# A change to a kernel

A Trainium2 kernel in raw Bass. Each change is traced through the code before it is run; then its result is given, and at the end why.

## The inputs

From the reference program:

~~~python
kernel_name = 'mk_adaln_attn_ffn_d1_seqx_r8_9f5fc6'
~~~

The reference program's inputs, by name, type and shape:

~~~text
x: float32 [8, 128, 128]
itok_B_0_2: int32 [8]
itok_B_0_8: int32 [8]
L0_cond_expert_wi: float32 [4, 128, 512]
L0_cond_expert_wo: float32 [4, 512, 128]
L0_cond_share_wi: float32 [3, 128, 512]
L0_cond_share_wo: float32 [3, 512, 128]
L0_cond_gate_vecs: float32 [3, 4]
L0_cond_gate_w1: float32 [512, 128]
L0_cond_gate_w2: float32 [128, 4]
L0_attn_Wq: float32 [128, 1024]
L0_attn_Wk: float32 [128, 1024]
L0_attn_Wv: float32 [128, 1024]
L0_attn_Wo: float32 [1024, 128]
L0_attn_bo: float32 [128]
L0_cond2_W1: float32 [10, 128, 32]
L0_cond2_b1: float32 [10, 32]
L0_cond2_W2: float32 [10, 32, 128]
L0_cond2_b2: float32 [10, 128]
L0_cond2_gamma: float32 [10, 128]
L0_cond2_beta: float32 [10, 128]
L0_ffn_ln1_w: float32 [128]
L0_ffn_c_attn_w: float32 [128, 384]
L0_ffn_c_proj_w: float32 [128, 128]
L0_ffn_ln2_w: float32 [128]
L0_ffn_router_w: float32 [128, 8]
L0_ffn_w1: float32 [128, 2048]
L0_ffn_w2: float32 [2048, 128]
~~~

## The kernel

This version passes the check below. Parts that the changes do not touch are left out, as marked.

~~~python
from contextlib import ExitStack
import concourse.bass as bass
from concourse import mybir
F32 = mybir.dt.float32
BF16 = mybir.dt.bfloat16
I32 = mybir.dt.int32
ALU = mybir.AluOpType
ACT = mybir.ActivationFunctionType
AX = mybir.AxisListType
P = 128
B = 8
D = 128
H = 16
HG = 4
NG = H // HG
NEG = -1.0e30
EPS = 1e-5
def build_program(nc, x, itype, ilang, exp_wi, exp_wo, sh_wi, sh_wo, gate_vecs, gate_w1, gate_w2,
                  wq, wk, wv, wo, bo, ad_w1, ad_b1, ad_w2, ad_b2, ad_gamma, ad_beta,
                  ln1_w, c_attn, c_proj, ln2_w, router_w, moe_w1, moe_w2, out):
    NT, E = gate_vecs.shape[0], exp_wi.shape[0]
    NS, FS = sh_wi.shape[0], sh_wi.shape[2]
    FC = FS // P
    A = ad_w1.shape[2]
    NE = router_w.shape[1]
    MC = moe_w1.shape[1] // NE // P
    DH1 = wq.shape[1] // H
    DH2 = D // H
    NCH = wq.shape[1] // P
    GB = 4
    GM = 2
    NP = 3
    with ExitStack() as ctx:
        def sb(name, shape, dt=F32):
            return ctx.enter_context(nc.sbuf_tensor(name, shape, dt))
        def sem(name):
            return ctx.enter_context(nc.semaphore(name))
        bank = [ctx.enter_context(nc.psum_tensor(f"bank{i}", [P, 512], F32)) for i in range(8)]
# ... lines 39 to 46 left out
        wq_s = sb("wq_s", [P, H * DH1])
        wk_s = sb("wk_s", [P, H * DH1])
        wv_s = sb("wv_s", [P, H * DH1])
        wo_s = sb("wo_s", [P, NCH, D])
# ... lines 51 to 66 left out
        ident = sb("ident", [P, P])
# ... lines 68 to 73 left out
        xbo = x_all
# ... lines 75 to 79 left out
        x2 = sb("x2", [P, B, D])
# ... lines 81 to 101 left out
        oT1 = sb("oT1", [P, NCH, P])
# ... lines 103 to 105 left out
        x3, xn, xg, yn, y_s, u2, zn, z_s = (eT[:, i] for i in range(B))
# ... lines 107 to 111 left out
        yT = sb("yT", [P, P])
# ... lines 113 to 117 left out
        q2_dram = [nc.dram_tensor(f"q2_dram{b}", [P, NP, P], BF16).ap() for b in range(B)]
        k2_dram = [nc.dram_tensor(f"k2_dram{b}", [NP, P, NP, P], BF16).ap() for b in range(B)]
# ... lines 120 to 133 left out
        ld_gate, ld_qkv, ld_wo, ld_ffn, ld_moe = sem("ld_gate"), sem("ld_qkv"), sem("ld_wo"), sem("ld_ffn"), sem("ld_moe")
# ... lines 135 to 141 left out
        shared_out, expert_out = sem("shared_out"), sem("expert_out")
        gate_mm, gate_relu, gate_q, gate_shift, gate_exp = (sem("gate_mm"), sem("gate_relu"), sem("gate_q"),
                                                            sem("gate_shift"), sem("gate_exp"))
        combined = sem("combined")
        proj_done, qv_evac, k_evac = sem("proj_done"), sem("qv_evac"), sem("k_evac")
        scores, negmax_done, exp_done, rinv_done, norm_done, pT_psum, pT_done, pv_done = (
            [sem(f"{name}{t}") for t in (1, 2)]
            for name in ("scores", "negmax_done", "exp_done", "rinv_done", "norm_done", "pT_psum", "pT_done", "pv_done"))
        oT_done, wo_done, x2_done = sem("oT_done"), sem("wo_done"), sem("x2_done")
        f1_mm, x2T_done, hA_done, x2b_done = sem("f1_mm"), sem("x2T_done"), sem("hA_done"), sem("x2b_done")
        var_done, rstd_done, y_done, yT_done = sem("var_done"), sem("rstd_done"), sem("y_done"), sem("yT_done")
# ... lines 153 to 155 left out
        oT2_done, out2_psum, u2_done, varz_done, rstdz_done = (sem("oT2_done"), sem("out2_psum"), sem("u2_done"),
                                                               sem("varz_done"), sem("rstdz_done"))
# ... lines 158 to 172 left out
        b_proj, b_adapt, b_score, b_probT, b_out1, b_out2 = bank[0], bank[1], bank[2:4], bank[4:6], bank[6], bank[7]
# ... lines 174 to 185 left out
        def at_step(s):
            return [e if 0 <= e < B else None for e in (s + 1, s, s - 1, s - 2, s - 4, s - 5, s - 6)]
        def hidden_bank(n):
            return bank[n % 4] if n < group_uses else (b_score[1], b_probT[1])[n % 2]
        def shared_bank(si):
            return bank[4 + si % 2] if si < NS else b_out2
        def picked_bank(b):
            return bank[6] if b < GB else b_adapt
# ... lines 194 to 200 left out
        def score2_bank(m):
            return b_score[1 if m < both_from else m % 2]
        def moe_bank(k):
            return b_proj if k < NE else (b_proj, b_adapt)[k % 2]
# ... lines 205 to 207 left out
        def hidden_moe(n):
            return (b_probT[0], b_score[0] if n < 4 else b_out1)[n % 2]
        def relu_sem(n):
            return relu_act if n % 2 == 0 else relu_dve
        def v2_heads(tile):
            per_group = tile[:, :].rearrange("p (g w) -> p g w", g=NG)[:, :, 0:P]
            return per_group.rearrange("p g (j c) -> p g j c", j=HG)[:, :, :, 0:DH2]
        block = ctx.enter_context(nc.Block())
        @block.sync
        def _(sp):
# ... lines 218 to 224 left out
            def load_experts(b):
                t = sp.value_load(idx[0:1, b:b + 1], min_val=0, max_val=E - 2)
                if b >= 3:
                    sp.wait_ge(down_done, picked_job[b - 3] + 1)
                sp.dma_start(ewi[b % 3][:, :, :], exp_wi[bass.ds(t, 2)].rearrange("e d f -> d e f")).then_inc(ld_exp[b % 3], 16)
                sp.dma_start(ewo[b % 3][:, :, :, :],
                             exp_wo[bass.ds(t, 2)].rearrange("e (c p) d -> p e c d", p=P)).then_inc(ld_exp[b % 3], 16)
            def load_adapter(b):
                n = sp.value_load(idx[0:1, B + b:B + b + 1], min_val=0, max_val=ad_w1.shape[0] - 1)
                s = b % 2
                if b >= 2:
                    sp.wait_ge(u_done, b - 1)
                row = lambda w: w[bass.ds(n, 1), :]
                sp.dma_start(aw1[s][:, :], ad_w1[bass.ds(n, 1)].rearrange("n h a -> (n h) a")).then_inc(ld_ad[s], 16)
                sp.dma_start(aw2[s][:, :], ad_w2[bass.ds(n, 1)].rearrange("n a h -> (n a) h")).then_inc(ld_ad[s], 16)
                sp.dma_start(ab1[s][:, :], row(ad_b1).rearrange("n a -> a n")).then_inc(ld_ad[s], 16)
                sp.dma_start(ab2[s][:, :], row(ad_b2).broadcast_to([P, D])).then_inc(ld_ad[s], 16)
                sp.dma_start(agam[s][:, :], row(ad_gamma).broadcast_to([P, D])).then_inc(ld_ad[s], 16)
                sp.dma_start(abet[s][:, :], row(ad_beta).broadcast_to([P, D])).then_inc(ld_ad[s], 16)
# ... lines 244 to 251 left out
            sp.dma_start(gw2[:, :], gate_w2).then_inc(ld_gate, 16)
            sp.dma_start(wq_s[:, :], wq).then_inc(ld_qkv, 16)
            sp.dma_start(wk_s[:, :], wk).then_inc(ld_qkv, 16)
            sp.dma_start(wv_s[:, :], wv).then_inc(ld_qkv, 16)
            load_experts(3)
            sp.dma_start(wo_s[:, :, :], wo.rearrange("(c p) d -> p c d", p=P)).then_inc(ld_wo, 16)
            for b in range(4, B):
                load_experts(b)
# ... lines 260 to 295 left out
        def _(pool):
            g = nc.gpsimd
            steps = [0]
            def link(ins):
                steps[0] += 1
                ins.then_inc(pool_chain, 1)
                pool.wait_ge(pool_chain, steps[0])
# ... lines 303 to 305 left out
            pool.wait_ge(id_done, 1)
            g.tensor_copy(ident_bf[:, :], ident[:, :]).then_inc(const_done, 1)
            g.memset(ones[:, :], 1.0).then_inc(const_done, 1)
            g.memset(minus_half[:, :], -0.5).then_inc(const_done, 1)
# ... lines 310 to 319 left out
            pool.wait_ge(ld_xb, 16)
            pool.wait_ge(ld_wo, 32)
            pool.wait_ge(xT_psum, B)
            g.tensor_tensor(xbo[:, :, :], x_all[:, :, :], bo_bc[:, :].unsqueeze(1).broadcast_to([P, B, D]),
                            ALU.add).then_inc(xbo_done, 1)
            def normalise(t, b, gr_):
                heads = slice(gr_ * HG, (gr_ + 1) * HG)
                part = prob[t][b % 2][:, heads, :]
                pool.wait_ge(rinv_done[t], NG * b + gr_ + 1)
                g.tensor_tensor(part, part, rinv[t][b % 2][:, heads].unsqueeze(2).broadcast_to([P, HG, P]),
                                ALU.mult).then_inc(norm_done[t], 1)
            def power(k, ready, count, done):
                pool.wait_ge(ready, count)
                g.tensor_tensor(rstd[:, k:k + 1], veps[:, k:k + 1], minus_half[:, :], ALU.pow).then_inc(done, 1)
            def split(a):
                q_and_k = pieces[a % 2][:, 0:2 * NP, :].rearrange("p (c i) t -> p c i t", c=2)
                pool.wait_ge(qk_done, a + 1)
                if a >= 2:
                    pool.wait_ge(pack_out, 64 * (a - 1))
                link(g.tensor_copy(q_and_k[:, :, 0, :], qk2[a % 2][:, :, :]))
                link(g.tensor_tensor(residue[:, :, :], qk2[a % 2][:, :, :], q_and_k[:, :, 0, :], ALU.subtract))
                link(g.tensor_copy(q_and_k[:, :, 1, :], residue[:, :, :]))
                g.tensor_tensor(q_and_k[:, :, 2, :], residue[:, :, :], q_and_k[:, :, 1, :], ALU.subtract).then_inc(split_done, 1)
                g.tensor_copy(pieces[a % 2][:, 2 * NP:3 * NP - 1, :],
                              pieces[a % 2][:, NP:2 * NP - 1, :]).then_inc(split_done, 1)
            for step in range(n_steps):
# ... lines 346 to 349 left out
                if a is not None:
                    pool.wait_ge(x2_done, a + 1)
                    pool.wait_ge(ld_ad[a % 2], 96 * (a // 2 + 1))
                    if a >= 1:
                        pool.wait_ge(var_done, 2 * a - 1)
                    g.tensor_tensor(x2b[:, :], x2[:, a, :], ab2[a % 2][:, :], ALU.add).then_inc(x2b_done, 1)
                for gr_ in range(NG):
                    if n1 is not None:
# ... lines 358 to 364 left out
                if c2 is not None:
                    power(2, varz_done, c2 + 1, rstdz_done)
                    g.tensor_tensor(acc[:, c2, :], u2[:, :], x2[:, c2, :], ALU.add).then_inc(acc_init, 1)
        @block.tensor
        def _(pe):
            mm = nc.tensor.matmul
            pe.wait_ge(id_done, 1)
            for b in range(B):
                pe.wait_ge(ld_x if b < GB else ld_xb, 16)
                nc.tensor.transpose(bank[6 + b // GB][:, (b % GB) * P:(b % GB + 1) * P], x_all[:, b, :],
                                    ident[:, :]).then_inc(xT_psum, 1)
            def up(k):
                job = jobs[k]
# ... lines 378 to 385 left out
                for j in range(uses[k]):
# ... lines 387 to 391 left out
                    elif n >= 4:
                        pe.wait_ge(relu_sem(n), (n - (4 if n < group_uses else 2)) // 2 + 1)
                    if job[0] == "shared":
                        last = mm(hidden_bank(n)[:, :], swi[:, i, j * P:(j + 1) * P],
# ... lines 396 to 401 left out
            def down(k):
                job = jobs[k]
                if job[0] == "shared":
                    _, grp, i = job
                    si = grp * NS + i
                    if si >= 2:
                        pe.wait_ge(shared_out, si - 1 if si < NS else si)
                    for c in range(FC):
                        n = first_use[k] + c
# ... lines 411 to 413 left out
                else:
                    b = job[1]
                    if b:
                        pe.wait_ge(expert_out, b)
                    else:
                        pe.wait_ge(xT_done, 2)
# ... lines 420 to 427 left out
            def gate_in(grp):
                entries = slice(grp * GB, (grp + 1) * GB)
                pe.wait_ge(ld_gate, 32)
                pe.wait_ge(shared_out, NS * (grp + 1))
                pe.wait_ge(expert_out, GB * (grp + 1))
                pe.wait_ge(xT_done, 2)
                parts = [eT[:, entries, 0]] + [sT[:, i, entries, 0] for i in range(NS)]
                for j, part in enumerate(parts):
                    last = mm(gate_bank[grp][:, 0:GB], gw1[:, j, :], part, start=(j == 0), stop=(j == NS))
                last.then_inc(gate_mm, 1)
            def gate_out(grp):
                pe.wait_ge(gate_q, grp + 1)
                pe.wait_ge(const_done, 4 + NE)
                mm(gate_bank[grp][:, GB:GB + GB * 4], ones[:, :], gq[:, :, :], start=True, stop=True).then_inc(gate_mm, 1)
            for k in range(group_jobs):
                up(k)
                if k:
                    down(k - 1)
            down(group_jobs - 1)
            gate_in(0)
            up(group_jobs)
            gate_out(0)
            up(group_jobs + 1)
            down(group_jobs)
            def project(b, j):
                pe.wait_ge(ld_qkv, 48)
                pe.wait_ge(combined, b + 1)
                if j == 0 and b:
                    pe.wait_ge(qv_evac, 4 * b)
                elif j in (1, 2):
                    pe.wait_ge(qv_evac, 4 * b + j)
                elif j in (3, 4):
                    pe.wait_ge(k_evac, 2 * b + j - 2)
                elif j == 5:
                    pe.wait_ge(qv_evac, 4 * b + 3)
                half = j % 2
                if j < 4:
                    w = wq_s if j < 2 else wk_s
                    for c in range(4):
                        ch = 4 * half + c
                        last = mm(b_proj[:, c * P:(c + 1) * P], w[:, ch * P:(ch + 1) * P], cT[:, b, :],
                                  start=True, stop=True)
                else:
                    last = mm(b_proj[:, :], cT[:, b, :], wv_s[:, half * 512:(half + 1) * 512], start=True, stop=True)
                last.then_inc(proj_done, 1)
            def free_scores(t, m):
                if m:
                    pe.wait_ge(exp_done[t], m)
            def score1(b, g):
                free_scores(0, b * NG + g)
                pe.wait_ge(qv_evac, 4 * b + 1 + g // 2)
                pe.wait_ge(k_evac, 2 * b + 1 + g // 2)
                for c in range(2):
                    ch = 2 * g + c
                    last = mm(b_score[0][:, c * 256:(c + 1) * 256], q1[b % 2][:, ch, :],
                              k1[b % 2][:, ch, :, :], start=True, stop=True)
                last.then_inc(scores[0], 1)
            def transpose_probs(t, b, g):
                m = b * NG + g
                pe.wait_ge(norm_done[t], m + 1)
                if m:
                    pe.wait_ge(pT_done[t], m)
                if t == 0 and m == (B - 1) * NG:
                    pe.wait_ge(gelu_done, 3)
                for h in range(HG):
                    last = nc.tensor.transpose(b_probT[t][:, h * P:(h + 1) * P],
                                               prob[t][b % 2][:, g * HG + h, :], ident[:, :])
                last.then_inc(pT_psum[t], 1)
            def values1(b, g):
                m = b * NG + g
                if g == 0 and b:
                    pe.wait_ge(x2_done, b)
                if g == 2:
                    pe.wait_ge(oT_done, 2 * b + 1)
                pe.wait_ge(qv_evac, 4 * b + 4)
                pe.wait_ge(pT_done[0], m + 1)
                for h in range(HG):
                    head = g * HG + h
                    ch, odd = divmod(head, 2)
                    last = mm(b_out1[odd * DH1:(odd + 1) * DH1, (ch % 4) * P:(ch % 4 + 1) * P],
                              v1[b % 2][:, head * DH1:(head + 1) * DH1], probT[0][m % 2][:, h, :],
                              start=True, stop=True)
                last.then_inc(pv_done[0], 1)
            def output1(b):
                pe.wait_ge(ld_wo, 32)
                pe.wait_ge(oT_done, 2 * b + 2)
                for c in range(NCH):
                    last = mm(b_out1[:, 0:D], oT1[:, c, :], wo_s[:, c, :], start=(c == 0), stop=(c == NCH - 1))
                last.then_inc(wo_done, 1)
            def adapter_transpose(a):
                pe.wait_ge(x2_done, a + 1)
                if a:
                    pe.wait_ge(qk_done, a)
                    pe.wait_ge(v_done, a)
                nc.tensor.transpose(b_adapt[:, 0:P], x2[:, a, :], ident[:, :]).then_inc(f1_mm, 1)
            def adapter_in(a):
                pe.wait_ge(ld_ad[a % 2], 96 * (a // 2 + 1))
                pe.wait_ge(x2T_done, a + 1)
                mm(b_adapt[0:A, 128:256], aw1[a % 2][:, :], x2T[:, :], start=True, stop=True).then_inc(f1_mm, 1)
            def adapter_out(a):
                pe.wait_ge(hA_done, a + 1)
                mm(b_adapt[:, 256:384], hA[:, :], aw2[a % 2][:, :], start=True, stop=True).then_inc(f1_mm, 1)
            def y_transpose(a):
                pe.wait_ge(y_done, a + 1)
                nc.tensor.transpose(b_adapt[:, 384:512], y_s[:, :], ident[:, :]).then_inc(f1_mm, 1)
            def project2(a):
                pe.wait_ge(ca_done, 1)
                pe.wait_ge(yT_done, a + 1)
                mm(b_adapt[:, 0:P], ca_s[:, 0:D], yT[:, :], start=True, stop=True)
                mm(b_adapt[:, P:2 * P], ca_s[:, D:2 * D], yT[:, :], start=True, stop=True)
                mm(b_adapt[:, 2 * P:3 * P], yT[:, :], ca_s[:, 2 * D:3 * D], start=True, stop=True).then_inc(f1_mm, 1)
            def score2(b, g):
                m = b * NG + g
                if m < both_from:
                    free_scores(1, m)
                elif m == both_from:
                    pe.wait_ge(gelu_done, 4)
                else:
                    pe.wait_ge(exp_done[1], m - 1)
                into = score2_bank(m)
                pe.wait_ge(ld_pack[b % 2], 96 * (b // 2 + 1))
                mm(into[:, :], ident_bf[:, :], causal[:, :, :], start=True, stop=False)
                for j in range(HG):
                    head = NG * j + g
                    last = mm(into[:, j * P:(j + 1) * P], q2p[b % 2][:, head, :], k2p[b % 2][:, head, :],
                              start=False, stop=(j == HG - 1))
                last.then_inc(scores[1], 1)
            def values2(b, g):
                m = b * NG + g
                if g == 0 and b:
                    pe.wait_ge(u2_done, b)
                pe.wait_ge(v_done, b + 1)
                pe.wait_ge(pT_done[1], m + 1)
                for j in range(HG):
                    cols = slice(32 * j, 32 * (j + 1))
                    last = mm(b_out2[cols, 0:P], v2[b % 4][:, g * P + 32 * j:g * P + 32 * (j + 1)],
                              probT[1][m % 2][:, j, :], start=(g == 0), stop=(g == NG - 1))
                last.then_inc(pv_done[1], 1)
            def output2(b):
                pe.wait_ge(oT2_done, b + 1)
                if b:
                    pe.wait_ge(zT_done, b)
                if b and b % GM == 0:
                    pe.wait_ge(lg_done, b // GM)
                mm(b_out2[:, 128:256], oT2[:, :], cp_s[:, :], start=True, stop=True).then_inc(out2_psum, 1)
            def z_transpose(b):
                pe.wait_ge(z_done, b + 1)
                if b + 1 < B:
                    pe.wait_ge(oT2_done, b + 2)
                nc.tensor.transpose(b_out2[:, 256:384], z_s[:, :], ident[:, :]).then_inc(zT_psum, 1)
            def router(grp):
                pe.wait_ge(zT_done, GM * (grp + 1))
                for bb in range(GM):
                    last = mm(b_out2[:, 384 + bb * NE:384 + (bb + 1) * NE], zT[:, grp * GM + bb, :], rw_s[:, :],
                              start=True, stop=True)
                last.then_inc(lg_psum, 1)
            def moe_in(n):
                g, e = divmod(n, NE)
                if n == 0:
                    pe.wait_ge(ld_moe, 32)
                    pe.wait_ge(pT_done[0], (B - 1) * NG)
                elif n == 1:
                    pe.wait_ge(exp_done[0], B * NG)
                elif n == 4:
                    pe.wait_ge(pT_done[0], B * NG)
                elif n == 5:
                    pe.wait_ge(x2_done, B)
                if e == 0:
                    pe.wait_ge(zT_done, GM * (g + 1))
                if n >= 2:
                    pe.wait_ge(gelu_done, n - 1)
                for c in range(MC):
                    last = mm(hidden_moe(n)[:, c * GM * P:(c + 1) * GM * P], mw1[:, (e * MC + c) * P:(e * MC + c + 1) * P],
                              zT[:, g * GM:(g + 1) * GM, :], start=True, stop=True)
                last.then_inc(moe_up, 1)
            def moe_out(k):
                e = k % NE
                if k == 0:
                    pe.wait_ge(qv_evac, 4 * B)
                elif k <= NE:
                    pe.wait_ge(moe_acc, k)
                elif k == NE + 1:
                    pe.wait_ge(qk_done, B)
                    pe.wait_ge(v_done, B)
                else:
                    pe.wait_ge(moe_acc, k - 1)
                pe.wait_ge(gelu_done, k + 1)
                for bb in range(GM):
                    for c in range(MC):
                        last = mm(moe_bank(k)[:, bb * P:(bb + 1) * P],
                                  hM[k % 4][:, (c * GM + bb) * P:(c * GM + bb + 1) * P], mw2[:, e * MC + c, :],
                                  start=(c == 0), stop=(c == MC - 1))
# ... lines 620 to 626 left out
            def moe(step, place):
                for n in chunks_at.get((step, place), ()):
                    moe_in(n)
                for k in units_at.get((step, place), ()):
                    moe_out(k)
            for step in range(n_steps):
# ... lines 633 to 635 left out
                for g in range(NG):
# ... lines 637 to 641 left out
                    if a is not None and g == 0:
                        adapter_transpose(a)
                    if pn is not None:
                        project(pn, g)
                    if c1 is not None and g:
                        values1(c1, g - 1)
                    if slot in up_in_slot:
                        up(up_in_slot[slot])
                    if slot in down_in_slot:
                        down(down_in_slot[slot])
                    if step == 2 and g == 0:
                        gate_out(1)
                    if c2 is not None:
                        transpose_probs(1, c2, g)
                    if n2 is not None:
                        score2(n2, g)
                    if a is not None and g == 0:
                        adapter_in(a)
                    if a is not None and g == 1:
                        adapter_out(a)
                    if c2 is not None and g:
                        values2(c2, g - 1)
                    moe(step, g)
                if c1 is not None:
                    values1(c1, NG - 1)
                if c2 is not None:
                    values2(c2, NG - 1)
                if pn is not None:
                    project(pn, 4)
                if a is not None:
                    y_transpose(a)
                if c1 is not None:
                    output1(c1)
                moe(step, "a")
                if r is not None:
                    z_transpose(r)
                if a is not None:
                    project2(a)
                if pn is not None:
                    project(pn, 5)
                moe(step, "b")
                if r is not None and r % GM == GM - 1:
                    router(r // GM)
                moe(step, "c")
                if c2 is not None:
                    output2(c2)
                moe(step, "d")
            moe_in(last_group)
            for k in range(last_group, n_units):
                if k + 1 < n_units:
                    moe_in(k + 1)
                moe_out(k)
        @block.scalar
        def _(act):
            a_ = nc.scalar.activation
            act.dma_start(idx_bc[:, :], itype.rearrange("(o b) -> o b", o=1).broadcast_to([P, B])).then_inc(ld_bc, 16)
            act.dma_start(gv[:, :, :], gate_vecs.rearrange("(o t) e -> o t e", o=1).broadcast_to([P, NT, E])).then_inc(ld_bc, 16)
            act.dma_start(bo_bc[:, :], bo.rearrange("(o d) -> o d", o=1).broadcast_to([P, D])).then_inc(ld_wo, 16)
            act.wait_ge(gv_done, 1)
            a_(gv[:, :, :], gv[:, :, :], ACT.Exp, scale=10.0).then_inc(gv_exp, 1)
            def relu(n):
                act.wait_ge(up_done, n + 1)
                if n >= 8:
                    act.wait_ge(down_done, job_of[n - 8] + 1)
                a_(hid[n % 8][:, :], hidden_bank(n)[:, :], ACT.Relu).then_inc(relu_act, 1)
            def shared_evac(k):
                _, grp, i = jobs[k]
                act.wait_ge(down_done, k + 1)
                a_(sT[:, i, grp * GB:(grp + 1) * GB, :], shared_bank(grp * NS + i)[:, :],
                   ACT.Copy).then_inc(shared_out, 1)
            def gate_relu_of(grp):
                act.wait_ge(gate_mm, 2 * grp + 1)
                if grp:
                    act.wait_ge(gate_q, grp)
                a_(gr[:, :], gate_bank[grp][:, 0:GB], ACT.Relu).then_inc(gate_relu, 1)
            def gate_exp_of(grp):
                part = slice(grp * GB, (grp + 1) * GB)
                act.wait_ge(gate_shift, grp + 1)
                a_(gl[:, part, :], gl[:, part, :], ACT.Exp).then_inc(gate_exp, 1)
            def relus(k):
                for n in range(first_use[k], first_use[k] + uses[k]):
                    if n % 2 == 0:
                        relu(n)
            def job_out(k):
                if jobs[k][0] == "shared":
                    shared_evac(k)
# ... lines 728 to 737 left out
            def exponentials(t, b, g):
                m = b * NG + g
                act.wait_ge(negmax_done[t], m + 1)
                if m >= 2 * NG:
                    act.wait_ge(pT_psum[t], m - 2 * NG + 1)
                for h in range(HG):
                    head = g * HG + h
                    shown = (score2_bank(m) if t else b_score[0])[:, h * P:(h + 1) * P]
                    last = a_(prob[t][b % 2][:, head, :], shown, ACT.Exp,
                              bias=negmax[t][b % 2][:, head:head + 1], accum_out=rowsum[t][b % 2][:, head:head + 1])
                last.then_inc(exp_done[t], 1)
            def evac_probs(t, b, g):
                m = b * NG + g
                act.wait_ge(pT_psum[t], m + 1)
                if m >= 2:
                    act.wait_ge(pv_done[t], m - 1)
                a_(probT[t][m % 2][:, :, :], b_probT[t][:, :], ACT.Copy).then_inc(pT_done[t], 1)
            def evac_q(b, half):
                act.wait_ge(proj_done, 6 * b + 1 + half)
                if b >= 2:
                    act.wait_ge(scores[0], NG * (b - 1))
                a_(q1[b % 2][:, 4 * half:4 * half + 4, :], b_proj[:, :], ACT.Copy,
                   scale=float(DH1) ** -0.5).then_inc(qv_evac, 1)
            def evac_v(b, half):
                act.wait_ge(proj_done, 6 * b + 5 + half)
                if b >= 2:
                    act.wait_ge(pv_done[0], NG * (b - 1))
                a_(v1[b % 2][:, half * 512:(half + 1) * 512], b_proj[:, :], ACT.Copy).then_inc(qv_evac, 1)
            def gelu(n):
                act.wait_ge(moe_up, n + 1)
                if n >= 4:
                    act.wait_ge(moe_down, n - 3)
                a_(hM[n % 4][:, :], hidden_moe(n)[:, :], ACT.Gelu).then_inc(gelu_done, 1)
            def router_exp(grp):
                part = slice(grp * GM, (grp + 1) * GM)
                act.wait_ge(r_shift, grp + 1)
                a_(r_c[:, part, :], r_a[:, part, :], ACT.Exp).then_inc(r_exp, 1)
            for j in range(6):
                if j < 2:
                    evac_q(0, j)
                elif j >= 4:
                    evac_v(0, j - 4)
                if j in up_in_projection:
                    relus(up_in_projection[j])
                if j in down_in_projection:
                    job_out(down_in_projection[j])
            for step in range(n_steps):
                pn, n1, c1, a, n2, c2, r = at_step(step)
                if step == 2:
                    gate_relu_of(1)
                if step in weights_at:
                    router_exp(weights_at[step])
                for g in range(NG):
                    slot = NG * step + g
                    if c1 is not None:
                        evac_probs(0, c1, g)
                    if n1 is not None:
                        exponentials(0, n1, g)
                    if pn is not None and g < 2:
                        evac_q(pn, g)
                    if c2 is not None:
                        evac_probs(1, c2, g)
                    if slot in up_in_slot:
                        relus(up_in_slot[slot])
                    if slot in down_in_slot:
                        job_out(down_in_slot[slot])
                    if step == 2 and g == 0:
                        gate_exp_of(1)
                    if n2 is not None:
                        exponentials(1, n2, g)
                    if a is not None and g == 0:
                        act.wait_ge(f1_mm, 5 * a + 2)
                        a_(hA[:, :], b_adapt[0:A, 128:256], ACT.Relu, bias=ab1[a % 2][:, :]).then_inc(hA_done, 1)
                    for n in chunks_at.get((step, g), ()):
                        gelu(n)
                if pn is not None:
                    evac_v(pn, 0)
                    evac_v(pn, 1)
                for place in "abcd":
                    for n in chunks_at.get((step, place), ()):
# ... lines 818 to 822 left out
        def _(dve):
            v = nc.vector
            steps = [0]
            def link(ins):
                steps[0] += 1
                ins.then_inc(dve_chain, 1)
                dve.wait_ge(dve_chain, steps[0])
            def bc(ap, n):
                return ap.unsqueeze(len(ap.shape)).broadcast_to(list(ap.shape) + [n])
# ... lines 832 to 835 left out
            for half in range(2):
                dve.wait_ge(xT_psum, GB * (half + 1))
                v.tensor_copy(xT[:, half * GB:(half + 1) * GB, :], bank[6 + half][:, :]).then_inc(xT_done, 1)
            dve.wait_ge(gv_exp, 1)
            link(v.tensor_reduce(gvm[:, :], gv[:, :, :], AX.X, ALU.add))
# ... lines 841 to 853 left out
            def relu(n):
                dve.wait_ge(up_done, n + 1)
                if n >= 8:
                    dve.wait_ge(down_done, job_of[n - 8] + 1)
                v.tensor_scalar(hid[n % 8][:, :], hidden_bank(n)[:, :], 0.0, None, ALU.max).then_inc(relu_dve, 1)
            def gate_products(grp):
                dve.wait_ge(gate_relu, grp + 1)
                if grp:
                    dve.wait_ge(gate_mm, 2 * grp)
                v.tensor_tensor(gq[:, :, :], bc(gr[:, :], 4), gw2[:, :].unsqueeze(1).broadcast_to([P, GB, 4]),
                                ALU.mult).then_inc(gate_q, 1)
            def gate_max(grp):
                part = slice(grp * GB, (grp + 1) * GB)
                dve.wait_ge(gate_mm, 2 * grp + 2)
                logits = gate_bank[grp][:, GB:GB + GB * 4].rearrange("p (b j) -> p b j", j=4)
                link(v.tensor_reduce(gm[:, part], logits, AX.X, ALU.max))
                v.tensor_tensor(gl[:, part, :], logits, bc(gm[:, part], 4), ALU.subtract).then_inc(gate_shift, 1)
            def gate_norm(grp):
                part = slice(grp * GB, (grp + 1) * GB)
                dve.wait_ge(gate_exp, grp + 1)
                link(v.tensor_reduce(gm[:, part], gl[:, part, :], AX.X, ALU.add))
                link(v.reciprocal(gm[:, part], gm[:, part]))
                link(v.tensor_tensor(gl[:, part, :], gl[:, part, :], bc(gm[:, part], 4), ALU.mult))
            def combine(b):
                grp = b // GB
                dve.wait_ge(expert_out, GB * (grp + 1))
                dve.wait_ge(shared_out, NS * (grp + 1))
                link(v.tensor_scalar(cT[:, b, :], eT[:, b, :], gl[:, b, 0:1], None, ALU.mult))
                for i in range(NS):
                    ins = v.scalar_tensor_tensor(cT[:, b, :], sT[:, i, b, :], gl[:, b, i + 1:i + 2], cT[:, b, :],
                                                 op0=ALU.mult, op1=ALU.add)
                    if i < NS - 1:
                        link(ins)
                ins.then_inc(combined, 1)
            def relus(k):
                for n in range(first_use[k], first_use[k] + uses[k]):
                    if n % 2:
                        relu(n)
            def job_out(k):
                if jobs[k][0] == "picked":
                    b = jobs[k][1]
                    dve.wait_ge(down_done, k + 1)
                    v.tensor_copy(eT[:, b, :], picked_bank(b)[:, 0:P]).then_inc(expert_out, 1)
            for k in range(group_jobs):
                relus(k)
# ... lines 899 to 909 left out
            def rowmax(t, b, g):
                m = NG * b + g
                dve.wait_ge(scores[t], m + 1)
                shown = score2_bank(m) if t else b_score[0]
                v.tensor_reduce(negmax[t][b % 2][:, g * HG:(g + 1) * HG],
                                shown[:, :].rearrange("p (h k) -> p h k", h=HG), AX.X, ALU.max,
                                negate=True).then_inc(negmax_done[t], 1)
            def inverse(t, b, g):
                dve.wait_ge(exp_done[t], NG * b + g + 1)
                v.reciprocal(rinv[t][b % 2][:, g * HG:(g + 1) * HG],
                             rowsum[t][b % 2][:, g * HG:(g + 1) * HG]).then_inc(rinv_done[t], 1)
            def evac_k(b, half):
                dve.wait_ge(pad_done, 2)
                dve.wait_ge(proj_done, 6 * b + 3 + half)
                if b >= 2:
                    dve.wait_ge(scores[0], NG * (b - 1))
                for odd in range(2):
                    rows = slice(odd * DH1, (odd + 1) * DH1)
                    last = v.tensor_copy(k1[b % 2][rows, 4 * half:4 * half + 4, odd, :],
                                         b_proj[rows, :].rearrange("p (c k) -> p c k", c=4))
                last.then_inc(k_evac, 1)
            def evac_o(b, half):
                dve.wait_ge(pv_done[0], NG * b + 2 * half + 2)
                if b:
                    dve.wait_ge(wo_done, b)
                v.tensor_copy(oT1[:, 4 * half:4 * half + 4, :], b_out1[:, :]).then_inc(oT_done, 1)
            def variance(k, src, done):
                link(v.bn_stats(stat[:, k, :], src))
                link(v.bn_aggr(mv[:, k, :], stat[:, k, :]))
                v.tensor_scalar(veps[:, k:k + 1], mv[:, k, 1:2], EPS, None, ALU.add).then_inc(done, 1)
            def standardise(k, dst, src):
                link(v.tensor_scalar(dst, src, mv[:, k, 0:1], rstd[:, k:k + 1], ALU.subtract, ALU.mult))
            def router_shift(grp):
                part = slice(grp * GM, (grp + 1) * GM)
                dve.wait_ge(lg_psum, grp + 1)
                v.tensor_copy(lg[:, part, :], b_out2[:, 384:384 + GM * NE]).then_inc(lg_done, 1)
                dve.wait_ge(lg_done, grp + 1)
                link(v.tensor_reduce(r_m[:, part], lg[:, part, :], AX.X, ALU.max))
                v.tensor_tensor(r_a[:, part, :], lg[:, part, :], bc(r_m[:, part], NE), ALU.subtract).then_inc(r_shift, 1)
# ... lines 949 to 952 left out
                def pick(dst):
                    link(v.tensor_tensor(b_, lg_, bc(m_, NE), ALU.is_equal))
                    link(v.tensor_tensor(b_, b_, rk, ALU.mult))
                    link(v.tensor_reduce(m_, b_, AX.X, ALU.max))
                    link(v.tensor_tensor(dst, rk, bc(m_, NE), ALU.is_equal))
# ... lines 958 to 962 left out
            def router_weights(grp):
                part = slice(grp * GM, (grp + 1) * GM)
                w_, m_ = wtok[:, part, :], r_m[:, part]
                dve.wait_ge(r_exp, grp + 1)
                link(v.tensor_tensor(w_, r_c[:, part, :], oh1[:, part, :], ALU.mult))
                link(v.tensor_reduce(m_, w_, AX.X, ALU.add))
                link(v.reciprocal(m_, m_))
                link(v.tensor_tensor(w_, w_, bc(m_, NE), ALU.mult))
            def moe_add(k):
                g, e = divmod(k, NE)
                if e == 0:
                    dve.wait_ge(acc_init, GM * (g + 1))
                dve.wait_ge(moe_down, k + 1)
                if e:
                    dve.wait_ge(moe_acc, k)
                for bb in range(GM):
                    b = g * GM + bb
                    last = v.scalar_tensor_tensor(acc[:, b, :], moe_bank(k)[:, bb * P:(bb + 1) * P],
                                                  wtok[:, b, e:e + 1], acc[:, b, :], op0=ALU.mult, op1=ALU.add)
                last.then_inc(moe_acc, 1)
            def moe_adds(step, place):
                for k in units_at.get((step, place), ()):
                    moe_add(k)
            for j in range(6):
                if j in (2, 3):
                    evac_k(0, j - 2)
                if j in up_in_projection:
                    relus(up_in_projection[j])
                if j in down_in_projection:
                    job_out(down_in_projection[j])
            for b in range(2, GB):
                combine(b)
            for step in range(n_steps):
                pn, n1, c1, a, n2, c2, r = at_step(step)
                if step == 2:
                    gate_products(1)
                for g in range(NG):
                    slot = NG * step + g
                    if n1 is not None:
                        rowmax(0, n1, g)
                        if g:
                            inverse(0, n1, g - 1)
                    if a is not None and g == 0:
                        dve.wait_ge(f1_mm, 5 * a + 1)
                        v.tensor_copy(x2T[:, :], b_adapt[:, 0:P]).then_inc(x2T_done, 1)
                    if pn is not None and g >= 2:
                        evac_k(pn, g - 2)
                    if a is not None and g == 2:
                        dve.wait_ge(rstd_done, 2 * a + 1)
                        standardise(0, xn[:, :], x3[:, :])
                        link(v.tensor_tensor(xg[:, :], xn[:, :], agam[a % 2][:, :], ALU.mult))
                        v.tensor_tensor(u_all[:, a, :], xg[:, :], abet[a % 2][:, :], ALU.add).then_inc(u_done, 1)
                        dve.wait_ge(u_done, a + 1)
                        variance(1, u_all[:, a, :], var_done)
                    if slot in up_in_slot:
                        relus(up_in_slot[slot])
                    if slot in down_in_slot:
                        job_out(down_in_slot[slot])
                    if step == 2 and g == 0:
                        gate_max(1)
                        gate_norm(1)
# ... lines 1024 to 1027 left out
                    if slot in combine_in_slot:
                        combine(combine_in_slot[slot])
                    if c1 is not None and g == 2:
                        evac_o(c1, 0)
                    if a is not None and g == 1:
                        dve.wait_ge(f1_mm, 5 * a + 3)
                        dve.wait_ge(x2b_done, a + 1)
                        link(v.tensor_tensor(x3[:, :], b_adapt[:, 256:384], x2b[:, :], ALU.add))
                        variance(0, x3[:, :], var_done)
                    if a is not None and g == 3:
                        dve.wait_ge(rstd_done, 2 * a + 2)
                        standardise(1, yn[:, :], u_all[:, a, :])
                        dve.wait_ge(ld_ffn, 80)
                        v.tensor_tensor(y_s[:, :], yn[:, :], ln1_bc[:, :], ALU.mult).then_inc(y_done, 1)
                    if r is not None and g == 1:
                        dve.wait_ge(rstdz_done, r + 1)
                        standardise(2, zn[:, :], u2[:, :])
                        v.tensor_tensor(z_s[:, :], zn[:, :], ln2_bc[:, :], ALU.mult).then_inc(z_done, 1)
                    if g == 0 and step in weights_at:
                        router_weights(weights_at[step])
                    moe_adds(step, g)
                if n1 is not None:
                    inverse(0, n1, NG - 1)
                if c1 is not None:
                    evac_o(c1, 1)
                if n2 is not None:
                    inverse(1, n2, NG - 1)
                if c2 is not None:
                    dve.wait_ge(pv_done[1], NG * (c2 + 1))
                    v.tensor_copy(oT2[:, :], b_out2[:, 0:P]).then_inc(oT2_done, 1)
                if a is not None:
                    dve.wait_ge(f1_mm, 5 * a + 4)
                    v.tensor_copy(yT[:, :], b_adapt[:, 384:512]).then_inc(yT_done, 1)
                if c1 is not None:
                    dve.wait_ge(wo_done, c1 + 1)
                    dve.wait_ge(xbo_done, 1)
                    v.tensor_tensor(x2[:, c1, :], b_out1[:, 0:D], xbo[:, c1, :], ALU.add).then_inc(x2_done, 1)
                moe_adds(step, "a")
                if r is not None:
                    dve.wait_ge(zT_psum, r + 1)
                    v.tensor_copy(zT[:, r, :], b_out2[:, 256:384]).then_inc(zT_done, 1)
                if a is not None:
                    dve.wait_ge(f1_mm, 5 * a + 5)
                    if a >= 2:
                        dve.wait_ge(split_done, 2 * (a - 1))
                    v.tensor_copy(qk2[a % 2][:, :, :], b_adapt[:, 0:2 * P]).then_inc(qk_done, 1)
                    if a >= 4:
                        dve.wait_ge(pv_done[1], NG * (a - 3))
                    dve.wait_ge(pad_done, 6)
                    v.tensor_copy(v2_heads(v2[a % 4]),
                                  b_adapt[:, 2 * P:3 * P].rearrange("p (j g d) -> p g j d", j=HG, g=NG)).then_inc(v_done, 1)
                moe_adds(step, "b")
                if r is not None and r % GM == GM - 1:
                    router_shift(r // GM)
                moe_adds(step, "c")
                if c2 is not None:
                    dve.wait_ge(out2_psum, c2 + 1)
                    if c2:
                        dve.wait_ge(acc_init, c2)
                    v.tensor_tensor(u2[:, :], b_out2[:, 128:256], u_all[:, c2, :], ALU.add).then_inc(u2_done, 1)
                    dve.wait_ge(u2_done, c2 + 1)
                    variance(2, u2[:, :], varz_done)
# ... lines 1090 to 1095 left out
_INS = ["x", "itok_B_0_2", "itok_B_0_8", "L0_cond_expert_wi", "L0_cond_expert_wo", "L0_cond_share_wi",
# ... lines 1097 to 1100 left out
_OUT_SHAPE = (8, 128, 128)
def kernel(**inputs):
# ... lines 1103 to 1107 left out
    for name in _INS:
        a = np.ascontiguousarray(inputs[name])
        arrays[f"in_{name}"] = a
        args.append(nc.dram_tensor(f"in_{name}", a.shape, mybir.dt.from_np(a.dtype), kind="ExternalInput").ap())
    args.append(nc.dram_tensor("out_0", _OUT_SHAPE, F32, kind="ExternalOutput").ap())
# ... lines 1113 to 1116 left out
~~~

## The check

Each version is built for the chip and then run in the instruction-level simulator with its race detector on. The run must end, and the outputs must be finite and agree with the reference within bounds. A version can fail by a data race, a semaphore race, a deadlock, NaN or inf, wrong values, a read of memory that it has not written, or a refusal by the build. The simulator fills memory that was never written with NaN and refuses most reads of bytes that still belong to an earlier tile. The race detector takes semaphore waits and drains, with what follows from them, as order. Queue order serves between TensorE's matmuls and transposes, except in the row-tile case below; on another engine it does not order a compute instruction's write after an earlier compute instruction's read, whatever the distance. It also counts as data races, when nothing orders them, two engines on one PSUM bank and 32-partition quadrant, reads included; two matmuls from different row tiles of one tiling mode into one bank and quadrant; and two Pool instructions in which different Q7 cores both read or both write the same 16 partitions, the cores being counted from each operand's start partition. A wait on an engine's compute instruction covers its earlier compute instructions. Most reads of SBUF or PSUM bytes last written under another tensor's name are refused, padding included.

## Change 1, to the kernel above

~~~diff
--- before.py
+++ after.py
@@ -455,14 +455,12 @@
                 if j == 0 and b:
                     pe.wait_ge(qv_evac, 4 * b)
                 elif j in (1, 2):
-                    pe.wait_ge(qv_evac, 4 * b + j)
-                elif j in (3, 4):
-                    pe.wait_ge(k_evac, 2 * b + j - 2)
-                elif j == 5:
-                    pe.wait_ge(qv_evac, 4 * b + 3)
+                    pe.wait_ge(k_evac, 2 * b + j)
+                elif j:
+                    pe.wait_ge(qv_evac, 4 * b + j - 2)
                 half = j % 2
                 if j < 4:
-                    w = wq_s if j < 2 else wk_s
+                    w = wk_s if j < 2 else wq_s
                     for c in range(4):
                         ch = 4 * half + c
                         last = mm(b_proj[:, c * P:(c + 1) * P], w[:, ch * P:(ch + 1) * P], cT[:, b, :],
@@ -496,7 +494,7 @@
             def values1(b, g):
                 m = b * NG + g
                 if g == 0 and b:
-                    pe.wait_ge(x2_done, b)
+                    pe.wait_ge(oT_done, 2 * b)
                 if g == 2:
                     pe.wait_ge(oT_done, 2 * b + 1)
                 pe.wait_ge(qv_evac, 4 * b + 4)
@@ -508,12 +506,17 @@
                               v1[b % 2][:, head * DH1:(head + 1) * DH1], probT[0][m % 2][:, h, :],
                               start=True, stop=True)
                 last.then_inc(pv_done[0], 1)
-            def output1(b):
-                pe.wait_ge(ld_wo, 32)
-                pe.wait_ge(oT_done, 2 * b + 2)
-                for c in range(NCH):
-                    last = mm(b_out1[:, 0:D], oT1[:, c, :], wo_s[:, c, :], start=(c == 0), stop=(c == NCH - 1))
-                last.then_inc(wo_done, 1)
+            def output1(b, half):
+                pe.wait_ge(oT_done, 2 * b + 1 + half)
+                if half == 0:
+                    pe.wait_ge(ld_wo, 32)
+                    pe.wait_ge(expert_out, B)
+                    if b >= 2:
+                        pe.wait_ge(var_done, 2 * (b - 2) + 1)
+                for c in range(half * NCH // 2, (half + 1) * NCH // 2):
+                    last = mm(b_adapt[:, 0:D], oT1[:, c, :], wo_s[:, c, :], start=(c == 0), stop=(c == NCH - 1))
+                if half:
+                    last.then_inc(wo_done, 1)
             def adapter_transpose(a):
                 pe.wait_ge(x2_done, a + 1)
                 if a:
@@ -529,10 +532,12 @@
                 mm(b_adapt[:, 256:384], hA[:, :], aw2[a % 2][:, :], start=True, stop=True).then_inc(f1_mm, 1)
             def y_transpose(a):
                 pe.wait_ge(y_done, a + 1)
-                nc.tensor.transpose(b_adapt[:, 384:512], y_s[:, :], ident[:, :]).then_inc(f1_mm, 1)
+                pe.wait_ge(gate_shift, 2)
+                nc.tensor.transpose(b_out2[:, 384:512], y_s[:, :], ident[:, :]).then_inc(f1_mm, 1)
             def project2(a):
                 pe.wait_ge(ca_done, 1)
                 pe.wait_ge(yT_done, a + 1)
+                pe.wait_ge(x2_done, min(a + 2, B))
                 mm(b_adapt[:, 0:P], ca_s[:, 0:D], yT[:, :], start=True, stop=True)
                 mm(b_adapt[:, P:2 * P], ca_s[:, D:2 * D], yT[:, :], start=True, stop=True)
                 mm(b_adapt[:, 2 * P:3 * P], yT[:, :], ca_s[:, 2 * D:3 * D], start=True, stop=True).then_inc(f1_mm, 1)
@@ -574,6 +579,7 @@
                 pe.wait_ge(z_done, b + 1)
                 if b + 1 < B:
                     pe.wait_ge(oT2_done, b + 2)
+                pe.wait_ge(yT_done, min(b + 5, B))
                 nc.tensor.transpose(b_out2[:, 256:384], z_s[:, :], ident[:, :]).then_inc(zT_psum, 1)
             def router(grp):
                 pe.wait_ge(zT_done, GM * (grp + 1))
@@ -591,7 +597,7 @@
                 elif n == 4:
                     pe.wait_ge(pT_done[0], B * NG)
                 elif n == 5:
-                    pe.wait_ge(x2_done, B)
+                    pe.wait_ge(oT_done, 2 * B)
                 if e == 0:
                     pe.wait_ge(zT_done, GM * (g + 1))
                 if n >= 2:
@@ -662,23 +668,24 @@
                     if c2 is not None and g:
                         values2(c2, g - 1)
                     moe(step, g)
+                if pn is not None:
+                    project(pn, 4)
                 if c1 is not None:
                     values1(c1, NG - 1)
+                    output1(c1, 0)
                 if c2 is not None:
                     values2(c2, NG - 1)
-                if pn is not None:
-                    project(pn, 4)
                 if a is not None:
                     y_transpose(a)
+                if pn is not None:
+                    project(pn, 5)
                 if c1 is not None:
-                    output1(c1)
+                    output1(c1, 1)
                 moe(step, "a")
                 if r is not None:
                     z_transpose(r)
                 if a is not None:
                     project2(a)
-                if pn is not None:
-                    project(pn, 5)
                 moe(step, "b")
                 if r is not None and r % GM == GM - 1:
                     router(r // GM)
@@ -753,7 +760,7 @@
                     act.wait_ge(pv_done[t], m - 1)
                 a_(probT[t][m % 2][:, :, :], b_probT[t][:, :], ACT.Copy).then_inc(pT_done[t], 1)
             def evac_q(b, half):
-                act.wait_ge(proj_done, 6 * b + 1 + half)
+                act.wait_ge(proj_done, 6 * b + 3 + half)
                 if b >= 2:
                     act.wait_ge(scores[0], NG * (b - 1))
                 a_(q1[b % 2][:, 4 * half:4 * half + 4, :], b_proj[:, :], ACT.Copy,
@@ -761,7 +768,7 @@
             def evac_v(b, half):
                 act.wait_ge(proj_done, 6 * b + 5 + half)
                 if b >= 2:
-                    act.wait_ge(pv_done[0], NG * (b - 1))
+                    act.wait_ge(pv_done[0], NG * (b - 2) + 2 * half + 2)
                 a_(v1[b % 2][:, half * 512:(half + 1) * 512], b_proj[:, :], ACT.Copy).then_inc(qv_evac, 1)
             def gelu(n):
                 act.wait_ge(moe_up, n + 1)
@@ -773,8 +780,8 @@
                 act.wait_ge(r_shift, grp + 1)
                 a_(r_c[:, part, :], r_a[:, part, :], ACT.Exp).then_inc(r_exp, 1)
             for j in range(6):
-                if j < 2:
-                    evac_q(0, j)
+                if j in (2, 3):
+                    evac_q(0, j - 2)
                 elif j >= 4:
                     evac_v(0, j - 4)
                 if j in up_in_projection:
@@ -793,8 +800,8 @@
                         evac_probs(0, c1, g)
                     if n1 is not None:
                         exponentials(0, n1, g)
-                    if pn is not None and g < 2:
-                        evac_q(pn, g)
+                    if pn is not None and g >= 2:
+                        evac_q(pn, g - 2)
                     if c2 is not None:
                         evac_probs(1, c2, g)
                     if slot in up_in_slot:
@@ -920,7 +927,7 @@
                              rowsum[t][b % 2][:, g * HG:(g + 1) * HG]).then_inc(rinv_done[t], 1)
             def evac_k(b, half):
                 dve.wait_ge(pad_done, 2)
-                dve.wait_ge(proj_done, 6 * b + 3 + half)
+                dve.wait_ge(proj_done, 6 * b + 1 + half)
                 if b >= 2:
                     dve.wait_ge(scores[0], NG * (b - 1))
                 for odd in range(2):
@@ -984,8 +991,8 @@
                 for k in units_at.get((step, place), ()):
                     moe_add(k)
             for j in range(6):
-                if j in (2, 3):
-                    evac_k(0, j - 2)
+                if j < 2:
+                    evac_k(0, j)
                 if j in up_in_projection:
                     relus(up_in_projection[j])
                 if j in down_in_projection:
@@ -1005,8 +1012,8 @@
                     if a is not None and g == 0:
                         dve.wait_ge(f1_mm, 5 * a + 1)
                         v.tensor_copy(x2T[:, :], b_adapt[:, 0:P]).then_inc(x2T_done, 1)
-                    if pn is not None and g >= 2:
-                        evac_k(pn, g - 2)
+                    if pn is not None and g < 2:
+                        evac_k(pn, g)
                     if a is not None and g == 2:
                         dve.wait_ge(rstd_done, 2 * a + 1)
                         standardise(0, xn[:, :], x3[:, :])
@@ -1054,14 +1061,16 @@
                     inverse(1, n2, NG - 1)
                 if c2 is not None:
                     dve.wait_ge(pv_done[1], NG * (c2 + 1))
+                    if a is not None:
+                        dve.wait_ge(f1_mm, 5 * a + 4)
                     v.tensor_copy(oT2[:, :], b_out2[:, 0:P]).then_inc(oT2_done, 1)
                 if a is not None:
                     dve.wait_ge(f1_mm, 5 * a + 4)
-                    v.tensor_copy(yT[:, :], b_adapt[:, 384:512]).then_inc(yT_done, 1)
+                    v.tensor_copy(yT[:, :], b_out2[:, 384:512]).then_inc(yT_done, 1)
                 if c1 is not None:
                     dve.wait_ge(wo_done, c1 + 1)
                     dve.wait_ge(xbo_done, 1)
-                    v.tensor_tensor(x2[:, c1, :], b_out1[:, 0:D], xbo[:, c1, :], ALU.add).then_inc(x2_done, 1)
+                    v.tensor_tensor(x2[:, c1, :], b_adapt[:, 0:D], xbo[:, c1, :], ALU.add).then_inc(x2_done, 1)
                 moe_adds(step, "a")
                 if r is not None:
                     dve.wait_ge(zT_psum, r + 1)
~~~

### Trace

1. The diff, in order.
- `project`: keys go first (j=0,1), then queries (2,3), then values; waits on `k_evac`/`qv_evac`; bank `b_proj`.
- `values1`: the g=0 wait becomes `oT_done, 2 * b`; bank `b_out1`.
- `output1(b, half)`: two halves of four chunks, now into `b_adapt[:, 0:D]`; `wo_done` rises only on half 1.
- `y_transpose`: into `b_out2[:, 384:512]`, with a wait on `gate_shift`. `project2` waits on `x2_done`; `z_transpose` waits on `yT_done`.
- `moe_in(5)`: waits on `oT_done, 2 * B`.
- PE step tail: project 4, values1, output1 half 0, values2, y_transpose, project 5, output1 half 1.
- ACT: `evac_q` counts and places; `evac_v` has a weaker `pv_done` wait.
- DVE: `evac_k` counts and places; an f1_mm wait before `oT2`; `yT` read from `b_out2`, x2 sum from `b_adapt`.

2. `b_proj` counts. Does every writer wait for the right reader?
- For b=1, `proj_done` goes 7, 8 (keys), 9, 10 (queries), 11, 12 (values).
- `evac_k` waits 6b+1+half = 7, 8; `evac_q` waits 9, 10; `evac_v` waits 11, 12.
- Writers: j=0 waits `qv_evac` 4; j=1 and 2 wait `k_evac` 3 and 4; j=3, 4, 5 wait `qv_evac` 5, 6, 7.
- ACT increments query, query, value, value, giving 5, 6, 7, 8, so each write follows the preceding read.
- For b=0, j=0 takes no branch, as `elif j` is false. For b=7 the last wait is 31 and `moe_out(0)` waits 32.
- The weights `wk_s if j < 2 else wq_s` match the destinations, and halves are 0,1,0,1. No gap here.

3. Does the new placement block an engine?
- DVE runs `evac_k(pn,0)` at g=0 and `evac_k(pn,1)` at g=1. PE issues `project(pn,g)` there before the job slots. `project(pn,2)` needs DVE's g=1; `project(pn,3)` needs ACT's g=2; `project(pn,4)` needs ACT's g=3. All point backwards.
- One new edge: DVE now waits at g=0 for `project(pn,0)`, which waits `combined, b + 1`. `combine(pn)` must therefore precede step pn-1, g=0 on DVE. The table `combine_in_slot` is left out.
- For b=4, `y_s` is `eT[:, 4]`, written at step 2, g=3, so `combine(4)` must already lie at slot 11 or earlier, before slot 12. For b=5 to 7 the printed lines do not fix the slot; `gate_norm(1)` at slot 8 makes the weights ready early. A small doubt remains.

4. `evac_v(b, half)` writes `v1[b%2]` columns half*512 onward. Heads of g=0,1 cover columns 0:512. Half 0 waits `pv_done` 4(b-2)+2, the end of g=1 two entries back; half 1 waits 4(b-1), the end of g=3. Those are the exact last readers. `evac_q` and `evac_k` keep `scores[0]` ≥ 4(b-1), the end of score1(b-2).

5. `b_out1` now holds only values1 after the expert phase. values1(b,0) waits `oT_done` 2b, which is `evac_o(b-1,1)`; g=2 waits 2b+1. At b=7 these are 14 and 15. `moe_in(5)` waits 16, the last `evac_o`. The x2 sum no longer reads this bank, so dropping `x2_done` loses no reader.

6. Output1 half 0 writes `b_adapt`. Is DVE's x3 read of `b_adapt[:, 256:384]` over?
- At step 2, c1=1 and a=0: the read wants `var_done` 1, but `if b >= 2` skips the wait. At step 3, c1=2 and a=1: the wait is `var_done` 1 where 3 would be needed. On its own this wait is one entry short.
- However `oT_done, 2 * b + 1 + half` comes first. `evac_o(c1,0)` runs on DVE at g=2, after the g=1 x3 sum in the same step, and a wait on an engine's compute instruction covers its earlier compute instructions.
- ACT's `hA` read is covered by adapter_out's `hA_done` wait; DVE's x2T read by `x2T_done`. At step 8 (c1=7, a=6) the same holds.

7. Step 1, c1=0: earlier `b_adapt` users are the picked experts with b≥4, and `expert_out, B` covers their copies. Can it block? DVE begins step 2 with `gate_products(1)`, behind `gate_relu` 2; ACT's relu needs gate_in(1), which needs `expert_out` 8. The evacuations of those jobs must therefore come before DVE's step 2. Job slots lie inside the g loop, so they precede PE's output1 in step 1. The wait resolves.

8. Is the split accumulation intact? The Trainium skill's PSUM page says a first matmul of a group clears the written bits of its whole bank and quadrants. Between halves PE issues values2 and y_transpose (`b_out2`) and project 5 (`b_proj`). None touches `b_adapt`. Chunks are 0..3 and 4..7; start only at 0, stop at 7. `oT1` chunks 4..7 are guarded by `oT_done` 2b+2, and the next `evac_o` waits `wo_done`, still one per entry.

9. After output1, DVE reads `b_adapt[:, 0:D]` behind `wo_done, c1 + 1`. project2(a) waits `x2_done` min(a+2, 8), where a+2=c1+1: 2 at step 2, 8 at step 8. At step 9 c1 is absent and 8 is already reached. At step 2 adapter_transpose(0) waits `x2_done` 1. The MoE's first use of `b_adapt` waits `qk_done` and `v_done` B. All three boundaries hold.

10. `b_out2` with y_transpose.
- Step 2: could gate or shared readers remain in the bank? `gate_shift` 2 comes after the gate logits read, and gate_in waited for the shared copies. `gate_bank` is defined in left-out lines; adapter_transpose(0), unguarded against it, and values1 argue against `b_adapt` and `b_out1`.
- Steps 3 and 4: project2 waited for yT, so the next y_transpose follows that read. The same closes values2(0,0) at step 5.
- Step 6: values2(1,0) waits `u2_done` 1, covering the previous u2 read. y_transpose comes after values2(c2,3); DVE's oT2 copy waits both `pv_done` and `f1_mm` 5a+4, so it does not meet the transpose.
- z_transpose(r) waits `yT_done` min(r+5, 8). With a=r+4 that is 5 at step 6 (r=0) and 8 at step 9 (r=3).
- At step 7 router(0) overwrites columns 384 onward after yT is copied; output2(2) waits `lg_done` 1, so step 8's y_transpose follows the logits read. output2's u2 read is covered by the next values2's `u2_done`.
- The bit clear by y_transpose falls after values2's closing group, so no sum is lost.

11. Tail cycle check, step 5. PE: project 4 needs ACT g=3; values1; output1 half 0 needs DVE g=2; y_transpose needs DVE's g=3 `y_done`; project 5 needs evac_v half 0; output1 half 1 needs `evac_o(c1,1)`, which needs values1(c1,3). DVE then waits `pv_done[1]`, `f1_mm` 5a+4 and `wo_done`, all already issued ahead of project2. `f1_mm` keeps five increments in the same order. There is no loop.

12. Weighing. No fault is certain in the printed lines. The riskiest new access is output1 half 0 into `b_adapt` against the x3 read, closed by `pe.wait_ge(oT_done, 2 * b + 1 + half)`, not by the `var_done` wait. The remaining uncertainty is the unseen `combine_in_slot` and `gate_bank`. The forecast is that the version passes.

Verdict before the run: it passes the check (chance of passing: 87 in 100).

### Result

The version passed the check.

## Why change 1 passed

A near version failed with a data race:

~~~text
PsumBankConflict: PSUM bank conflict (core 0): DVE READ(bank7) and the earlier PE WRITE(bank7) both use PSUM bank 7, partitions 0-31, and nothing orders them: the earlier instruction is PE instruction #660 and engine DVE is only synchronized with PE instructions through #659.
Prior Instruction I-2035 :  PE Matmult wait:S[gate_shift]>=2 out=[dt.float32@bank7_set+384:[[512, 128], [1, 128]]] in=[dt.float32@ident_set:[[128, 128], [1, 128]], dt.float32@eT_set+512:[[1024, 128], [1, 128]]] start_tensor_calc=True stop_tensor_calc=True is_transpose=True tile_size=(128, 128) tile_position=(0, 0)  update:S[f1_mm]++1
[cut]
~~~

From that version to this one:

~~~diff
--- before.py
+++ after.py
@@ -1062,4 +1062,6 @@
                 if c2 is not None:
                     dve.wait_ge(pv_done[1], NG * (c2 + 1))
+                    if a is not None:
+                        dve.wait_ge(f1_mm, 5 * a + 4)
                     v.tensor_copy(oT2[:, :], b_out2[:, 0:P]).then_inc(oT2_done, 1)
                 if a is not None:
~~~

The easiest place to break is bank 7, `b_out2`. The change moves the `y_s` transpose there (`b_out2[:, 384:512]`), while DVE reads `b_out2[:, 0:P]` for `oT2`. The columns are disjoint. The check, and the Trainium skill's PSUM page, still forbid two engines on one bank and quadrant with nothing ordering them.

PE issues `values2(c2, NG - 1)` and then, next among its matmuls, `y_transpose(a)`. `pv_done[1]` covers only the first.

The near version lacked `dve.wait_ge(f1_mm, 5 * a + 4)` ahead of the copy. Its message names a PE transpose of `eT_set+512` (that is `y_s`, `eT[:, 4]`) into `bank7_set+384`, PE #660, with DVE synchronized only through #659. The DVE reader's line is cut; it is likely the `oT2` copy, and #659 the last values2 matmul.

With the wait, at step 5 (a=3, c2=0) DVE needs `f1_mm` 19, the transpose's own increment. PE's next write to bank 7 is `z_transpose`, held by `oT2_done` and `yT_done`, or, where there is none, `output2`, held by `oT2_done`. The wait closes no cycle, since `y_transpose` needs only `y_done` from DVE's g=3 and `gate_shift` 2.

In the kernel before the change the transpose went to `b_adapt[:, 384:512]`, so this pair did not share a bank.

On a chip. No chip run of this version is shown, and a pass in the simulator leaves that open.

The trace in hindsight. The forecast was right. Step 10 decided it: the `oT2` copy "waits both `pv_done` and `f1_mm` 5a+4", the very line the near version lacked; step 12 nevertheless ranked output1 into `b_adapt` as the riskier access.

Step 5 is false in "`b_out1` now holds only values1 after the expert phase": `hidden_moe` also uses `b_out1` for odd n from 5 on, as that step's own `moe_in(5)` shows. Step 7's list of earlier `b_adapt` users is incomplete: `hidden_bank(n)` is `bank[n % 4]` for n below `group_uses`, so bank 1 also held hidden tiles. Those have odd n and are read by DVE's `relu` before its last expert copy, so the `expert_out, B` wait covers them too.

Step 3 rested on the left-out `combine_in_slot`, step 7 on the left-out position of `gate_in(1)`, and step 10 on a guess about `gate_bank`. The pass settles that, in the simulator, the earlier `evac_k` and the `expert_out, B` wait do not deadlock and the gate readers do not conflict with the transpose.

To carry over. When a PE write moves into another PSUM bank, list every other engine's access to that bank, whatever the columns, and check for each either that its wait covers the moved write, and not only the PE instruction that produced its data, or that the moved write waits for that access.
